# A change to a kernel

A Trainium2 kernel in raw Bass. Each change is traced through the code before it is run; then its result is given, and at the end why.

## The inputs

The reference program's inputs, by name, type and shape:

~~~text
x: float32 [16, 128, 256]
ctx_512: float32 [16, 128, 128]
itok_BxS2xS_0_7: int32 [16, 128, 128]
L0_attn_W_Q: float32 [16, 256, 64]
L0_attn_b_Q: float32 [16, 64]
L0_attn_W_K: float32 [16, 256, 64]
L0_attn_b_K: float32 [16, 64]
L0_attn_W_V: float32 [16, 256, 64]
L0_attn_b_V: float32 [16, 64]
L0_attn_W_O: float32 [16, 64, 256]
L0_attn_b_O: float32 [256]
L0_xattn_proj_in: float32 [8, 512, 256]
L0_xattn_proj_out: float32 [8, 256, 512]
L0_ffn_router_w: float32 [256, 16]
L0_ffn_wg_r: float32 [16, 256, 64]
L0_ffn_wu_r: float32 [16, 256, 64]
L0_ffn_wd_r: float32 [16, 64, 256]
L0_ffn_wg_s: float32 [2, 256, 128]
L0_ffn_wu_s: float32 [2, 256, 128]
L0_ffn_wd_s: float32 [2, 128, 256]
L1_attn_Wqkv: float32 [256, 768]
L1_attn_Wproj: float32 [256, 256]
L1_attn_bproj: float32 [256]
L1_xattn_Wq: float32 [256, 256]
L1_xattn_bq: float32 [256]
L1_xattn_Wk: float32 [128, 256]
L1_xattn_bk: float32 [256]
L1_xattn_Wv: float32 [128, 256]
L1_xattn_bv: float32 [256]
L1_xattn_Wo: float32 [256, 256]
L1_xattn_bo: float32 [256]
L1_ffn_gate_w: float32 [8, 256]
L1_ffn_gate_b: float32 [8]
L1_ffn_rms_w: float32 [8]
L1_ffn_w1: float32 [8, 256, 512]
L1_ffn_b1: float32 [8, 512]
L1_ffn_w2: float32 [8, 512, 256]
L1_ffn_b2: float32 [8, 256]
~~~

## The kernel

This version passes the check below. Parts that the changes do not touch are left out, as marked.

~~~python
import math
import concourse.bass as bass
from concourse import mybir
DT = mybir.dt
F32, F32R, BF16, I32 = DT.float32, DT.float32r, DT.bfloat16, DT.int32
ACT = mybir.ActivationFunctionType
ALU = mybir.AluOpType
AX = mybir.AxisListType
P = 128
B, S, D = 16, 128, 256
DC = D // P
GB = 4
NG = B // GB
GT = GB * S
H = 16
QH = 4
NQ = GB * H // QH
E_OUT, E_HID = 8, 512
HC = E_HID // P
R_N, R_MID, SH_HID = 16, 64, 256
FC = (SH_HID + R_N * R_MID) // P
SC = SH_HID // P
LN_EPS = 1e-5
NEG = -float(2 ** 30)
C1 = 1
HD = 16
# ... lines 27 to 29 left out
class Region:
    def __init__(self, nc, start, size):
        self.nc, self.start, self.at, self.end = nc, start, start, start + size
    def place(self, name, shape, dt):
        size = 1
        for n in shape[1:]:
            size *= n
        size = (size * (2 if dt == BF16 else 4) + 31) // 32 * 32
        t = self.nc.alloc_sbuf_tensor_at(name, shape, dt, offset=self.at)
        self.at += size
        assert self.at <= self.end, (name, self.at - self.start)
        return t
    def again(self):
        return Region(self.nc, self.start, self.end - self.start)
# ... lines 44 to 57 left out
def program(nc, x_in, ctxT_in, itokT_in, w_a1, w_e1i, w_e1o, w_ffn, w_a4, w_a5, w_e6i, w_e6o,
# ... lines 59 to 67 left out
    r2 = Region(nc, r1.end, nc.sbuf_usable_end - r1.end - 64)
    X = keep.place("X", [P, B, D], F32)
    raw = [keep.place(f"raw{i}", [P, RAW], F32) for i in range(2)]
    ident = keep.place("ident", [P, P], F32)
# ... lines 72 to 82 left out
    stats = keep.place("stats", [P, B, 6], F32)
    mv = keep.place("mv", [P, B, 2], F32)
    veps = keep.place("veps", [P, B], F32)
    rstd = keep.place("rstd", [P, B], F32)
    mhalf = keep.place("mhalf", [P, B], F32)
    ng = keep.place("ng", [P, B], F32)
# ... lines 89 to 93 left out
    ps = nc.alloc_psum_tensor("ps", [P, 8, GT], F32)
    def pair(region, name, shape):
        return region.place(name + "_h", shape, F32R), region.place(name + "_l", shape, F32R)
    wA1 = pair(r1, "wA1", [P, 8 * RAW])
    r1b = r1.again()
# ... lines 99 to 118 left out
    b2sum = r3b.place("b2sum", [P, D], F32)
# ... lines 120 to 136 left out
    stage_done = sem("stage_done")
    out_stored = sem("out_stored")
# ... lines 139 to 157 left out
    W = Stage()
# ... lines 159 to 213 left out
    def w_pool(pool):
        s = W.s
        for p in range(NP + 6):
# ... lines 217 to 223 left out
            if 0 <= p - 1 < NP:
                pool.wait_ge(s["rec_done"], p)
                for half in range(2):
                    own = W.Pr[:, (p - 1) % 3, half, :, :]
# ... lines 228 to 233 left out
    def w_tensor(pe, after):
        s = W.s
        def g_fill(F):
            if F >= 2:
                pe.wait_ge(s["g_evac"], F - 1)
            return ps[:, WG0 + F % 2, :]
        def transposed_x(G):
            pe.wait_ge(x_loaded[G // 2], 16)
            bank = g_fill(w_fill(G, "x"))
            for ch in range(DC):
                for j in range(GW):
                    at = (ch * GW + j) * S
                    last = nc.tensor.transpose(bank[:, at:at + S], X[:, GW * G + j, ch * P:(ch + 1) * P], ident[:, :])
            last.then_inc(s["g_full"], 1)
        def project(G, kind, j):
# ... lines 249 to 251 left out
            bank = g_fill(w_fill(G, kind, j))
# ... lines 253 to 260 left out
        def project_v(G, j):
            if G == 0 and j == 0:
                pe.wait_ge(prep_done, U_A1 + 6)
            bank = g_fill(w_fill(G, "v", j))
# ... lines 265 to 356 left out
    def w_scalar(act, after):
        s = W.s
        def x_hi(G):
            F = w_fill(G, "x")
# ... lines 361 to 400 left out
    def w_vector(v, link, extra, c2, after):
        s = W.s
        def fill(kind, i):
            G, j = i
            F = w_fill(G, kind, j)
            bank = ps[:, WG0 + F % 2, :]
# ... lines 407 to 433 left out
        def z_lo(p):
            v.wait_ge(s["zt_hi"], p + 1)
            own = slice(p % 2 * 4, p % 2 * 4 + 4)
# ... lines 437 to 457 left out
            nc.vector.tensor_scalar(veps[:, c:c + 1], mv[:, c, 1:2], LN_EPS, None, ALU.add).then_inc(s["ln_var"], 1)
# ... lines 459 to 500 left out
        v.wait_ge(s["x_done"], B)
    NU = 2 * NG * HC
    NG_STEPS = 13
    def mix_setup(tag, gelu, win, wout, first, pair0, per):
        c = Stage()
        c.gelu, c.win, c.wout = gelu, win, wout
# ... lines 507 to 510 left out
        c.hT = pair(m, tag + "hT", [P, HC, GT])
        if gelu:
            c.slots, c.slot0 = slots6, slots6[0]
            c.h32 = m.place(tag + "h32", [P, 2, GT], F32)
            c.lg = r3b.place(tag + "lg", [P, B, E_OUT], F32)
            c.ex = r3b.place(tag + "ex", [P, B, E_OUT], F32)
            c.t1 = r3b.place(tag + "t1", [P, B], F32)
            c.t2 = r3b.place(tag + "t2", [P, B], F32)
            c.b1 = r3b.place(tag + "b1", [P, 2, HC], F32)
        else:
            c.slots = [pair(m, f"{tag}w{i}", [P, 2 * RAW]) for i in range(2)]
# ... lines 522 to 528 stand in the diff
    def load_unit(sp, base, k, src, ncols):
        sp.wait_ge(prep_done, base + (k - 1))
        sp.dma_start(raw[k % 2][:, 0:ncols], src).then_inc(raw_loaded[k % 2], 16)
    def split_unit(v, base, k, w, ncols, on=nc.vector, quarter=None, whole=None):
        v.wait_ge(raw_loaded[k % 2], (base + (k - k % 2)) * 8 + 16)
        if quarter:
            cols_q, n = quarter
            on.tensor_scalar(raw[k % 2][:, 0:cols_q], raw[k % 2][:, 0:cols_q], 1 / 4.0, None, ALU.mult).then_inc(quartered, 1)
            v.wait_ge(quartered, n)
        on.tensor_scalar(w[0], raw[k % 2][:, 0:ncols], 1.0, None, ALU.mult).then_inc(split_hi, 1)
        v.wait_ge(split_hi, base + (k + 1))
        if whole is not None:
            n_whole = whole.shape[1]
            last = on.tensor_copy(whole, raw[k % 2][:, ncols - n_whole:ncols])
            if n_whole < ncols:
                last.then_inc(split_whole, 1)
                on.tensor_tensor(w[1][:, 0:ncols - n_whole], raw[k % 2][:, 0:ncols - n_whole], w[0][:, 0:ncols - n_whole].bitcast(F32),
                                 ALU.subtract).then_inc(split_whole, 1)
                v.wait_ge(split_whole, 2)
                v.sem_inc(prep_done, 1)
# ... lines 549 to 551 left out
        on.tensor_tensor(w[1], raw[k % 2][:, 0:ncols], w[0].bitcast(F32), ALU.subtract).then_inc(prep_done, 1)
    def cut(w, at, n):
        return [t[:, at:at + n] for t in w]
    def mix_sync(sp, c):
        with sp.Fori(0, E_OUT // 2) as i:
            base = i * c.per + c.pair0
            odd, even = i * 2 + 1, (i * 2 + 2) % E_OUT
            load_unit(sp, base, 0, c.win[bass.ds(odd, 1)].rearrange("a p n -> (a p) n"), RAW)
            load_unit(sp, base, 1, c.wout[bass.ds(odd, 1)].rearrange("a p n -> (a p) n"), RAW)
            if not c.gelu:
                for k in range(2):
                    load_unit(sp, base, 2 + k, w_ffn[:, bass.ds(i * (2 * FU) + k * FU, FU)], FU)
            load_unit(sp, base, c.per - 2, c.win[bass.ds(even, 1)].rearrange("a p n -> (a p) n"), RAW)
            load_unit(sp, base, c.per - 1, c.wout[bass.ds(even, 1)].rearrange("a p n -> (a p) n"), RAW)
    M_EARLY_X, M_EARLY = 6, 4
# ... lines 567 to 574 stand in the diff
                start.append(("l", NG - 1))
            start.append(("d", u - 2))
# ... lines 577 to 587 stand in the diff
        def transposed_x(k):
            g, ch = divmod(k, DC)
            if ch == 0:
                pe.wait_ge(*((N.s["x_done"], (NG + g + 1) * GB) if c.gelu else (W.s["x_done"], (g + 1) * GB)))
            if k == 0 and not c.gelu:
                pe.wait_ge(W.s["g_evac"], w_fill(NGW - 1, "v", 3) + 1)
            if c.gelu and k == 0:
                pe.wait_ge(N.s["g_evac"], n_filled(NGG - 1, NF - 1))
                pe.wait_ge(N.s["z_ready"], NSEQS - GB)
            if c.gelu and k in (4, 7):
                pe.wait_ge(c.s["lg_taken"], 2 if k == 4 else 3)
            pe.wait_ge(c.s["g_evac"], k + (2 if c.gelu and k < M_EARLY_X else 1))
            for j in range(GB):
                last = nc.tensor.transpose(ps[:, mix_x_bank(c, k), j * S:(j + 1) * S], X[:, g * GB + j, ch * P:(ch + 1) * P], ident[:, :])
            last.then_inc(c.s["g_full"], 1)
        def logits(g):
            pe.wait_ge(c.s["g_evac"], max(g + 1, 2) * DC + 2)
            if g > 0:
                pe.wait_ge(c.s["lg_taken"], g)
# ... lines 607 to 609 left out
            last.then_inc(c.s["logits"], 1)
        def up(i, u):
            e2, r = divmod(u, NG * HC)
            g, ch = divmod(r, HC)
            first = type(i) is int
            if first and ch == 0 and e2 == 0:
                pe.wait_ge(c.s["g_evac"], (g + 1) * DC + 2)
            if first and u < 2 and not c.gelu:
                pe.wait_ge(W.s["p_exp"], 2 * NP - 1 + u)
            if first and u == 0:
                pe.wait_ge(prep_done, c.first + 1)
            elif r == 0:
                pe.wait_ge(prep_done, i * c.per + (c.pair0 + 2 * e2))
            slot = c.slot0 if first and e2 == 0 else c.slots[e2]
            wh, wl = (t[:, 0:RAW].rearrange("p (k n) -> p k n", k=DC) for t in slot)
            pe.wait_ge(c.s["lo_ready"], i * NU + u + 1)
            for k in range(DC):
# ... lines 627 to 634 stand in the diff
            pe.wait_ge(c.s["lo_ready"], i * NU + u + 3)
            if ch == 0:
                pe.wait_ge(c.s["comb_done"], i * (2 * B) + GB * (q + 1))
            slot = c.slot0 if type(i) is int and e2 == 0 else c.slots[e2]
            wh, wl = (t[:, RAW:2 * RAW].rearrange("p (k n) -> p k n", k=HC) for t in slot)
            for j in range(GB):
                acc = ps[:, (2, 6)[q % 2] + j // 2, (j % 2) * D:(j % 2 + 1) * D]
# ... lines 642 to 651 stand in the diff
            elif kind in "ud":
# ... lines 653 to 663 stand in the diff
            if c.gelu and u == 0:
                act.wait_ge(c.s["b1_ready"], i + 1)
            act.wait_ge(c.s["u_full"], i * NU + u + 1)
            if c.gelu:
                bias = c.b1[:, e2, ch:ch + 1]
                nc.scalar.activation(c.h32[:, u % 2, :], ps[:, u % 2, :], ACT.Gelu, bias=bias)
                nc.scalar.activation(c.hT[0][:, ch, :], ps[:, u % 2, :], ACT.Gelu, bias=bias).then_inc(c.s["hi_ready"], 1)
            else:
                nc.scalar.activation(c.hT[0][:, ch, :], ps[:, u % 2, :], ACT.Relu).then_inc(c.s["hi_ready"], 1)
        def transposed_x(k):
            g, ch = divmod(k, DC)
            act.wait_ge(c.s["g_full"], k + 1)
            nc.scalar.activation(c.XT[0][:, g, ch, :], ps[:, mix_x_bank(c, k), :], ACT.Identity).then_inc(c.s["xt_hi"], 1)
        return {"x": transposed_x, "u": hidden}
    def mix_scalar(act, c, parts):
# ... lines 679 to 684 left out
        with act.Fori(1, E_OUT // 2) as i:
            for u in range(NU):
                hidden(i, u)
    def mix_pool(pool, c):
        if c.gelu:
            gate_root(pool, c, 1)
            pool.wait_ge(c.s["b2_step"], 4)
            pool.wait_ge(c.s["step"], NG_STEPS + 8)
# ... lines 693 to 700 stand in the diff
        own = slice(half * 8, half * 8 + 8)
        pool.wait_ge(c.s["step"], half * NG_STEPS + 4)
        nc.gpsimd.tensor_tensor(c.t2[:, own], c.t1[:, own], mhalf[:, own], ALU.pow).then_inc(c.s["rstd_ready"], 1)
    def gate_setup(pool, c):
        nc.gpsimd.memset(ebase[:, :, :], math.exp(2.0)).then_inc(c.s["b2_step"], 1)
        pool.wait_ge(b2_loaded, 16)
        for i, half in enumerate((4, 2)):
            nc.gpsimd.tensor_tensor(b2rows[:, 0:half, :], b2rows[:, 0:half, :], b2rows[:, half:2 * half, :],
                                    ALU.add).then_inc(c.s["b2_step"], 1)
            pool.wait_ge(c.s["b2_step"], 2 + i)
        nc.gpsimd.tensor_tensor(b2sum[:, :], b2rows[:, 0, :], b2rows[:, 1, :], ALU.add).then_inc(c.s["b2_step"], 1)
    def take_logits(v, c, g):
        v.wait_ge(c.s["logits"], g + 1)
        nc.vector.reduce_sum(c.ex[:, g * GB:(g + 1) * GB, :],
                             ps[:, 5, 0:GB * 2 * E_OUT].rearrange("p (b t e) -> p b e t", b=GB, t=2), AX.X).then_inc(c.s["lg_taken"], 1)
    def gate_scale(v, c, at, part):
        def step(ins):
            c.n[0] += 1
            ins.then_inc(c.s["step"], 1)
            v.wait_ge(c.s["step"], c.n[0])
        half = at // 2 if part == 2 and at >= 2 else at
        own = slice(at * GB, (at + 1) * GB) if part == 2 and at >= 2 else slice(at * 8, at * 8 + 8)
# ... lines 723 to 751 left out
        v.sem_inc(c.s["g_evac"], 2)
        v.sem_inc(c.s["lo_ready"], 2)
        v.sem_inc(c.s["comb_done"], (1 if c.gelu else 2) * GB)
    def mix_transposed_x(v, c, k):
        g, ch = divmod(k, DC)
        v.wait_ge(c.s["xt_hi"], k + 1)
        nc.vector.tensor_tensor(c.XT[1][:, g, ch, :], ps[:, mix_x_bank(c, k), :], c.XT[0][:, g, ch, :].bitcast(F32),
                                ALU.subtract).then_inc(c.s["g_evac"], 1)
    def mix_biases(c, i):
        if c.gelu:
            nc.vector.tensor_scalar(c.b1[:, :, :].rearrange("p a b -> p (a b)"), col_b1[:, bass.ds(i * (2 * HC), 2 * HC)],
                                    1.0, None, ALU.mult).then_inc(c.s["b1_ready"], 1)
    def mix_vector_parts(v, c):
        def hidden(i, u):
            ch = u % HC
            v.wait_ge(c.s["hi_ready"], i * NU + u + 1)
# ... lines 768 to 773 left out
        def weights(i, u):
# ... lines 775 to 777 left out
                split_unit(v, base, k, cut(c.slots[1], k * RAW, RAW), RAW)
            if u in (8, 12) and not c.gelu:
                k = (u - 8) // 4
                split_unit(v, base, 2 + k, [t[:, bass.ds(i * (2 * FU) + k * FU, FU)] for t in wF], FU)
            if u in (20, 24):
# ... lines 783 to 800 stand in the diff
                gate = ng[:, t:t + 1] if c.gelu else gates[:, t, bass.ds(i * 2 + e2, 1)]
                acc = ps[:, (2, 6)[q % 2] + j // 2, (j % 2) * D:(j % 2 + 1) * D]
                nc.vector.scalar_tensor_tensor(X[:, t, :], acc, gate, X[:, t, :], ALU.mult, ALU.add).then_inc(c.s["comb_done"], 1)
        def stats_of(g):
            seqs = range(g * GB, (g + 1) * GB)
            v.wait_ge(c.s["comb_done"], (E_OUT - 1) * B + (g + 1) * GB + 2 * GB)
            for t in seqs:
                n[0] += 1
                nc.vector.bn_stats(stats[:, t, :], X[:, t, :]).then_inc(c.s["step"], 1)
            v.wait_ge(c.s["step"], n[0])
            for t in seqs:
                n[0] += 1
                nc.vector.bn_aggr(mv[:, t, :], stats[:, t, :]).then_inc(c.s["step"], 1)
            v.wait_ge(c.s["step"], n[0])
            own = slice(g * GB, (g + 1) * GB)
            nc.vector.tensor_scalar(veps[:, own].unsqueeze(2), mv[:, own, 1:2], LN_EPS, None, ALU.add).then_inc(c.s["ln_var"], 1)
        def normalise(g):
            v.wait_ge(c.s["rstd_ready"], g + (3 if c.gelu else 1))
            for t in range(g * GB, (g + 1) * GB):
                nc.vector.tensor_scalar(X[:, t, :], X[:, t, :], mv[:, t, 0:1], rstd[:, t:t + 1],
                                        ALU.subtract, ALU.mult).then_inc(c.s["x_done"], 1)
        for kind, k in mix_order(c):
# ... lines 823 to 826 left out
                weights(0, k)
            elif kind == "w":
                weights(0, k)
            elif kind == "g":
# ... lines 831 to 864 stand in the diff
    F3.XT = pair(m, "f3XT", [P, DC, GT])
# ... lines 866 to 876 stand in the diff
    F3.mr = m.place("f3mr", [P, GB, R_N + 6], F32)
    F3.comb = m.place("f3comb", [P, GB, R_N], F32)
# ... lines 879 to 884 stand in the diff
    FG = 2 + FC - SC + DC
    LO_ROWS = 32
    F_LINKS = 19 + 2 * GB
    def ffn_order(first, last):
        order = [("l", 0), ("e", 0)]
        if not first:
            order.append(("a", 0))
        order.append(("r", 0))
        for c in range(FC + 1):
# ... lines 894 to 916 left out
    def ffn_evac(g, k):
        return g * FG + (DC + k + 3)
    FL, FT, FX = 0, 1, 2 + FC - SC
    def ffn_sync(sp):
        s = F3.s
        with sp.Fori(1, NG) as g:
            sp.wait_ge(s["xt_hi"], g * DC + C1)
            sp.dma_start(F3.Xs[:, :, :], X[:, bass.ds(g * GB, GB), :]).then_inc(s["xs_loaded"], 16)
    def ffn_selector_pool(pool):
        s = F3.s
        nc.gpsimd.memset(F3.sel32[:, :, :], 0.0).then_inc(s["sel_pool"], 1)
        pool.wait_ge(s["sel_pool"], 1)
        sel = F3.sel32[:, :, :].rearrange("e c (a m) -> e c a m", a=2)
        for n, row in enumerate((0, LO_ROWS)):
            nc.gpsimd.affine_select(out=sel, in_=sel, compare_op=ALU.not_equal, fill=1.0, base=-row,
                                    pattern=[[-2, FC - SC], [-1, 2], [0, R_MID]], channel_multiplier=1).then_inc(s["sel_pool"], 1)
            if n == 0:
                pool.wait_ge(s["sel_pool"], 2)
    def ffn_pool(pool):
        s = F3.s
        nc.gpsimd.memset(n_Km[0:6 * HD, :, :, :, :].bitcast(F32), 0.0).then_inc(zeroed, 1)
        nc.gpsimd.memset(n_V[:, :, :, :, :], 1.0).then_inc(zeroed, 1)
# ... lines 939 to 951 stand in the diff
            for part in range(2):
                at = (part * FC + c) * P
                for k in range(DC):
                    last = split3(nc, ps[:, 2 * part + c % 2, :], wgu[0][:, k, at:at + P], wgu[1][:, k, at:at + P],
                                  F3.XT[0][:, k, :], F3.XT[1][:, k, :], k == 0, k == DC - 1)
            last.then_inc(s["gu_full"], 1)
        def spread(g, c):
            bank = g_fill(g, c)
            if c == SC:
                pe.wait_ge(s["g_evac"], ffn_evac(g, FT))
            nc.tensor.matmul(bank, F3.sel[:, c - SC, :], F3.combT[:, :], start=True, stop=True).then_inc(s["g_full"], 1)
        def down(g, c):
            pe.wait_ge(s["h_ready"], g * FC + c + 1 + C1)
            if c == 0:
                pe.wait_ge(s["r_done"], g * GB + C1)
            for j in range(GB):
                acc = ps[:, 6 + j // 2, (j % 2) * D:(j % 2 + 1) * D]
                last = split3(nc, acc, F3.hT[0][:, c % 3, j * S:(j + 1) * S], F3.hT[1][:, c % 3, j * S:(j + 1) * S],
                              wd[0][:, c, :], wd[1][:, c, :], c == 0 and j % 2 == 0, c == FC - 1 and j % 2 == 1,
# ... lines 971 to 986 stand in the diff
            for j in range(GB):
                xh, xl = ([x[:, i, j * S:(j + 1) * S] for i in range(DC)] for x in F3.XT)
                last = router_products(nc, bank[:, j * 2 * R_N:(j + 1) * 2 * R_N], xh, xl, rw, R_N)
            last.then_inc(s["g_full"], 1)
        def gates_transposed(g):
            bank = g_fill(g, FT)
            pe.wait_ge(s["comb_ready"], g + 1)
            for j in range(GB):
                last = nc.tensor.transpose(bank[0:R_N, j * S:(j + 1) * S], F3.comb[:, j, :], ident[:, :])
            last.then_inc(s["g_full"], 1)
        def steps(g, order):
            for kind, c in order:
                if kind == "x":
                    transposed_x(g, c)
                elif kind == "l":
                    logits(g)
                elif kind == "u":
                    up(g, c)
                elif kind == "c":
                    gates_transposed(g)
                elif kind == "s":
                    spread(g, c)
# ... lines 1009 to 1016 stand in the diff
        act.sem_inc(s["sg_ready"], 2)
        act.sem_inc(s["xt_hi"], C1)
        def transposed_x(g, ch):
            act.wait_ge(s["g_full"], ffn_full(g, FX + ch))
            nc.scalar.activation(F3.XT[0][:, ch, :], ps[:, 4 + ch % 2, :], ACT.Identity).then_inc(s["xt_hi"], 1)
        def steps(g, order):
            for kind, c in order:
                if kind == "x":
                    transposed_x(g, c)
                elif kind == "e":
                    act.wait_ge(s["g_evac"], ffn_evac(g, FL))
                    nc.scalar.activation(F3.pr[:, :, 0:R_N], F3.lg[:, :, :], ACT.Exp).then_inc(s["soft_exp"], 1)
                elif kind == "u":
                    act.wait_ge(s["gu_full"], g * FC + c + 1)
                    nc.scalar.activation(F3.gs[:, c % 2, :], ps[:, c % 2, :], ACT.Silu).then_inc(s["sg_ready"], 1)
                elif kind == "h":
                    if c < SC:
                        act.wait_ge(s["t_done"], g * FC + c + 3)
                    else:
                        act.wait_ge(s["g_evac"], ffn_evac(g, c))
                    nc.scalar.activation(F3.hT[0][:, c % 3, :], F3.h32[:, c % 2, :], ACT.Identity).then_inc(s["hi_ready"], 1)
        for ch in range(DC):
            transposed_x(-1, ch)
        ffn_groups(act, steps)
    def ffn_selector(v):
        v.wait_ge(F3.s["sel_pool"], 3)
        nc.vector.tensor_copy(F3.sel[:, :, :], F3.sel32[:, :, :]).then_inc(F3.s["sel_ready"], 1)
    def ffn_transposed_x(v, g, ch):
        s = F3.s
        v.wait_ge(s["xt_hi"], (g + 1) * DC + ch + 1 + C1)
        nc.vector.tensor_tensor(F3.XT[1][:, ch, :], ps[:, 4 + ch % 2, :], F3.XT[0][:, ch, :].bitcast(F32),
                                ALU.subtract).then_inc(s["g_evac"], 1)
    def ffn_vector_start(v):
        s = F3.s
        v.sem_inc(s["g_evac"], 2)
# ... lines 1052 to 1063 stand in the diff
        def logits(g):
            v.wait_ge(s["g_full"], ffn_full(g, FL))
            lgp = ps[:, 4, 0:GB * 2 * R_N].rearrange("p (b t e) -> p b e t", b=GB, t=2)
            link(nc.vector.reduce_sum(F3.comb[:, :, :], lgp, AX.X))
            link(nc.vector.reduce_max(F3.t1[:, :], F3.comb[:, :, :], AX.X))
            nc.vector.tensor_tensor(F3.lg[:, :, :], F3.comb[:, :, :], over(F3.t1[:, :], R_N), ALU.subtract).then_inc(s["g_evac"], 1)
        def router(g):
            v.wait_ge(s["soft_exp"], g + 1)
            probs = F3.pr[:, :, 0:R_N]
# ... lines 1073 to 1085 left out
            nc.vector.tensor_tensor(F3.comb[:, :, :], F3.comb[:, :, :], over(F3.t2[:, :], R_N), ALU.mult).then_inc(s["comb_ready"], 1)
# ... lines 1087 to 1094 left out
                nc.vector.tensor_tensor(F3.h32[:, c % 2, :], F3.tt[:, c % 2, :], ps[:, 4 + c % 2, :], ALU.mult).then_inc(s["g_evac"], 1)
                v.wait_ge(s["g_evac"], ffn_evac(g, c))
        def gates_transposed(g):
            v.wait_ge(s["g_full"], ffn_full(g, FT))
            src = ps[0:R_N, 4 + FT % 2, :]
            hi, lo = F3.combT[0:R_N, :], F3.combT[LO_ROWS:LO_ROWS + R_N, :]
            link(nc.vector.tensor_copy(hi, src))
            nc.vector.tensor_tensor(lo, src, hi.bitcast(F32), ALU.subtract).then_inc(s["g_evac"], 1)
# ... lines 1103 to 1108 left out
        def norm_stats(g):
# ... lines 1110 to 1117 left out
            nc.vector.tensor_scalar(veps[:, 0:GB].unsqueeze(2), mv[:, 0:GB, 1:2], LN_EPS, None, ALU.add).then_inc(s["ln_var"], 1)
        def norm(g):
            v.wait_ge(s["rstd_ready"], g + 1)
            for j in range(GB):
                nc.vector.tensor_scalar(X[:, g * GB + j, :], F3.r[:, j, :], mv[:, j, 0:1], rstd[:, j:j + 1],
                                        ALU.subtract, ALU.mult).then_inc(s["x_done"], 1)
            v.wait_ge(s["x_done"], (g + 1) * GB)
        def steps(g, order):
            if type(g) is not int:
                link.begin(g, 1, F_LINKS)
            for kind, c in order:
                if kind == "x":
                    ffn_transposed_x(v, g, c)
                elif kind == "l":
                    logits(g)
                elif kind == "a":
# ... lines 1134 to 1141 stand in the diff
                        split_unit(v, U_A4, k, cut(wA4, at, n), n, quarter=(D, k + 1) if k < 2 else None, whole=None if k < 2 else wo4[:, (k - 2) * D:(k - 1) * D])
                elif kind == "c":
                    gates_transposed(g)
                elif kind == "h":
                    v.wait_ge(s["hi_ready"], g * FC + c + 1)
                    nc.vector.tensor_tensor(F3.hT[1][:, c % 3, :], F3.h32[:, c % 2, :], F3.hT[0][:, c % 3, :].bitcast(F32),
                                            ALU.subtract).then_inc(s["h_ready"], 1)
# ... lines 1149 to 1157 left out
        def last_norm():
            norm_stats(NG - 1)
            norm(NG - 1)
# ... lines 1161 to 1191 left out
    SB = (0, 1)
# ... lines 1193 to 1250 left out
    def n_sync(sp, beside):
# ... lines 1252 to 1256 left out
        def lay_keys(j, *only):
            for x in only or range(2):
                for t in range(3):
                    own = slice(HD * (3 * x + t), HD * (3 * x + t + 1))
                    lay(N.Km[:, :, x, :, :], j, own, N.Kc[t // 2], x, N.k_laid)
        def lay_queries(j, *only):
            for x in only or range(2):
                for t in range(3):
                    own = slice(HD * (3 * x + t), HD * (3 * x + t + 1))
# ... lines 1266 to 1337 left out
    def n_tensor(pe, after):
        s = N.s
        def g_fill(*f):
            F = n_place[f]
            if F >= 2:
                pe.wait_ge(*n_taken(n_ring[F - 2]))
            return n_bank(f)
        def transposed_x(G, ch):
            g = G % NG
            if ch == 0:
                if G < NG:
                    pe.wait_ge(F3.s["x_done"], (g + 1) * GB)
                else:
                    pe.wait_ge(s["x_done"], (g + 1) * GB)
            bank = g_fill("x", (G, ch))
            for j in range(GB):
                last = nc.tensor.transpose(bank[:, j * S:(j + 1) * S], X[:, g * GB + j, ch * P:(ch + 1) * P], ident[:, :])
            last.then_inc(s["g_full"], 1)
# ... lines 1356 to 1361 left out
        def project(G, kind, w, ch, xh, xl):
            bank = g_fill(kind, (G, ch))
# ... lines 1364 to 1367 left out
        def project_v(G, b):
            c = n_of(G)
            kh, kl = of_context(G) if c.cross else of_x(G)
            bank = g_fill("v", (G, b))
# ... lines 1372 to 1375 left out
        def scores(n):
# ... lines 1377 to 1384 left out
            bank = ps[:, SB[n % 2], :]
# ... lines 1386 to 1415 left out
        def back_z(B):
            pe.wait_ge(s["zr_ready"], B + 1)
            if ("zb", B) in n_place:
                bank = g_fill("zb", B)
            else:
                pe.wait_ge(s["g_evac"], n_filled(NGG - 1, NF - 1))
                pe.wait_ge(s["z_ready"], B)
                bank = n_bank(("zb", B))
# ... lines 1424 to 1538 left out
    def n_vector(v, link, beside, c6, after):
        s = N.s
        def lo_qk(G, kind, ch):
# ... lines 1542 to 1544 left out
            src = n_bank((kind, (G, ch)))
# ... lines 1546 to 1552 left out
        def value(G, b):
# ... lines 1554 to 1556 left out
            src = n_bank(("v", (G, b)))[:, 0:D].rearrange("p (h e) -> p h e", h=H)
# ... lines 1558 to 1623 left out
    class Link:
# ... lines 1625 to 1637 left out
        def end(self, beyond):
# ... lines 1639 to 1642 left out
    with block as block:
        @block.sync
        def _(sp):
            def load_x(g):
                own = slice(g * GB, (g + 1) * GB)
# ... lines 1648 to 1668 left out
            sp.wait_ge(stage_done, 2)
# ... lines 1670 to 1672 left out
            sp.wait_ge(stage_done, 3)
            def load_e6():
                load_unit(sp, U_E6, 0, w_e6i[0], RAW)
                load_unit(sp, U_E6, 1, w_e6o[0], RAW)
                load_ctx(sp, 0, N.ctxg[:, :], N.s["ctx_loaded"])
            def load_b2():
                sp.wait_ge(N.s["o_full"], NG * GB)
                sp.sem_inc(waited_sp, 1)
# ... lines 1681 to 1691 stand in the diff
            pool.wait_ge(consts_pool, 1)
            nc.gpsimd.affine_select(out=ident[:, :], in_=ident[:, :], compare_op=ALU.not_equal, fill=1.0, base=0,
                                    pattern=[[-1, P]], channel_multiplier=1).then_inc(consts_pool, 1)
            nc.gpsimd.memset(causal[:, :, :], 0.0).then_inc(consts_pool, 1)
            nc.gpsimd.memset(band[:, :, :], 0.0).then_inc(consts_pool, 1)
# ... lines 1697 to 1707 left out
            pool.wait_ge(stage_done, 1)
            ffn_selector_pool(pool)
            mix_pool(pool, M2)
            pool.wait_ge(stage_done, 2)
            ffn_pool(pool)
            pool.wait_ge(stage_done, 3)
            def split_a5(k):
                split_unit(pool, U_A5, k, cut(wA5, k * 768, 768), 768, nc.gpsimd, quarter=(2 * D, 3) if k == 0 else None,
# ... lines 1716 to 1718 left out
            n_pool(pool, {3: lambda: split_a5(0), 7: lambda: split_a5(1), 19: lambda: split_e6(0), 23: lambda: split_e6(1),
                          NQUADS - 11: lambda: gate_setup(pool, M6)})
            mix_pool(pool, M6)
        @block.tensor
        def _(pe):
# ... lines 1724 to 1731 stand in the diff
            n_tensor(pe, m6)
            mix_tensor(pe, M6, m6)
        @block.scalar
        def _(act):
            m2 = mix_scalar_parts(act, M2)
            w_scalar(act, m2)
            mix_scalar(act, M2, m2)
# ... lines 1739 to 1743 left out
        def _(v):
            link = Link(v)
            def constants():
                nc.vector.memset(mhalf[:, :], -0.5).then_inc(consts_dve, 1)
                v.wait_ge(consts_pool, 7)
                nc.vector.tensor_copy(identb[:, :], ident[:, :]).then_inc(consts_dve, 1)
                nc.vector.tensor_scalar(bq5[:, :], col_bq5, 1 / 4.0, None, ALU.mult).then_inc(consts_dve, 1)
# ... lines 1751 to 1755 left out
                for w, col in both:
                    nc.vector.tensor_tensor(w[:, :, 1, :], col, w[:, :, 0, :].bitcast(F32), ALU.subtract).then_inc(consts_dve, 1)
# ... lines 1758 to 1761 left out
            v.wait_ge(small_loaded, 48)
            w_vector_start(v)
            mix_vector_start(v, M2)
            m2 = mix_vector_parts(v, M2)
            w_vector(v, link, {("q", (0, 0)): lambda: split_a1(2), ("q", (0, 1)): lambda: split_a1(3), ("q", (0, 2)): constants,
# ... lines 1767 to 1779 stand in the diff
            n_vector(v, link, last_norm, M6, m6)
            v.sem_inc(M6.s["comb_done"], GB)
            v.sem_inc(stage_done, 1)
            mix_vector(v, M6, m6)
            v.sem_inc(stage_done, 1)
def kernel(**inputs):
# ... lines 1786 to 1808 left out
    down = [a[f"L0_ffn_wd_{n}"].reshape(-1, 256) for n in "sr"]
# ... lines 1810 to 1826 left out
    for name, v in x.items():
        v = np.ascontiguousarray(v)
        arrays[f"in_{name}"] = v
        args.append(nc.dram_tensor(f"in_{name}", v.shape, mb.dt.from_np(v.dtype), kind="ExternalInput").ap())
    args.append(nc.dram_tensor("out_0", (16, 128, 256), mb.dt.float32, kind="ExternalOutput").ap())
# ... lines 1832 to 1834 left out
~~~

## The check

Each version is built for the chip and then run in the instruction-level simulator with its race detector on. The run must end, and the outputs must be finite and agree with the reference within bounds. A version can fail by a data race, a semaphore race, a deadlock, NaN or inf, wrong values, a read of memory that it has not written, or a refusal by the build. The simulator fills memory that was never written with NaN and refuses most reads of bytes that still belong to an earlier tile.

## Change 1, to the kernel above

~~~diff
--- before.py
+++ after.py
@@ -522,7 +522,7 @@
             c.slot0 = [Region(nc, r1.start + at * KB, 8 * KB).place(f"{tag}w{at}", [P, 2 * RAW], F32R) for at in (8, 40)]
         c.end, c.n = m.at, [0]
         c.s = signals(tag, "g_full xt_hi g_evac u_full hi_ready lo_ready d_full comb_done ln_var rstd_ready x_done "
-                           "logits lg_taken ex_ready step b1_ready b2_step")
+                           "logits lg_taken ex_ready step b1_ready b2_step half_full")
         return c
     M2 = mix_setup("m2", False, w_e1i, w_e1o, U_E0, U_PAIR, 6)
     M6 = mix_setup("m6", True, w_e6i, w_e6o, U_E6, U_PAIR6, 4)
@@ -567,8 +567,8 @@
     def mix_order(c):
         start = [] if c.gelu else [("d", 0), ("d", 1)]
         beside = {6: [("g", (1, 0))], 8: [("g", (1, 1))], 13: [("g", (2, 2))], 17: [("g", (3, 2))]} if c.gelu else {}
-        for u in range(M_EARLY, NU + 2):
-            start += [("u", u)] if u < NU else []
+        for u in range(M_EARLY, NU):
+            start.append(("u", u))
             if u == M_EARLY:
                 start.append(("w", M_EARLY - 1))
             if c.gelu and u == 6:
@@ -577,11 +577,11 @@
             if u == 5:
                 start += [("x", 6), ("x", 7)]
             start += beside.get(u, [])
-            if u < NU and u % HC == 2 and u >= HC + 2 and (c.gelu or u != HC + 2):
+            if u % HC == 2 and u >= HC + 2 and (c.gelu or u != HC + 2):
                 start.append(("c", u // HC - 1))
             elif u == 2 * HC and not c.gelu:
                 start.append(("c", 0))
-        return start + [("c", 2 * NG - 1)]
+        return start
     def mix_x_bank(c, k):
         return 5 if c.gelu and k < M_EARLY_X else 4 + k % 2
     def mix_tensor_parts(pe, c):
@@ -627,8 +627,8 @@
                 last = split3(nc, ps[:, u % 2, :], wh[:, k, ch * P:(ch + 1) * P], wl[:, k, ch * P:(ch + 1) * P],
                               c.XT[0][:, g, k, :], c.XT[1][:, g, k, :], k == 0, k == DC - 1)
             last.then_inc(c.s["u_full"], 1)
-        def down(i, u):
-            e2 = u // (NG * HC)
+        def down(i, u, halves=False):
+            e2 = u // (NG * HC) % 2
             q, ch = divmod(u, HC)
             if type(i) is int and u == 0:
                 pe.wait_ge(prep_done, c.pair0)
@@ -642,10 +642,12 @@
                 last = split3(nc, acc, c.hT[0][:, ch, j * S:(j + 1) * S], c.hT[1][:, ch, j * S:(j + 1) * S],
                               wh[:, ch, :], wl[:, ch, :], ch == 0 and j % 2 == 0, ch == HC - 1 and j % 2 == 1,
                               skip_group_check=True)
-            if ch == HC - 1:
+                if halves and j % 2 == 1:
+                    last.then_inc(c.s["half_full"], 1)
+            if ch == HC - 1 and not halves:
                 last.then_inc(c.s["d_full"], 1)
         return {"x": transposed_x, "l": logits, "u": up, "d": down}
-    def mix_tensor(pe, c, parts):
+    def mix_tensor(pe, c, parts, between=None):
         for kind, k in mix_order(c):
             if kind in "xl":
                 parts[kind](k)
@@ -653,11 +655,14 @@
                 parts[kind](0, k)
         up, down = parts["u"], parts["d"]
         with pe.Fori(1, E_OUT // 2) as i:
-            for u in range(NU + 2):
-                if u < NU:
-                    up(i, u)
-                if u >= 2:
-                    down(i, u - 2)
+            for u in range(NU):
+                up(i, u)
+                down(i, u - 2)
+        i = E_OUT // 2
+        down(i, -2)
+        if between:
+            between()
+        down(i, -1, halves=c.gelu)
     def mix_scalar_parts(act, c):
         def hidden(i, u):
             e2, ch = u // (NG * HC), u % HC
@@ -693,8 +698,10 @@
             for g in range(2, NG):
                 own = slice(g * GB, (g + 1) * GB)
                 nc.gpsimd.tensor_tensor(c.ex[:, own, :], ebase[:, :, :], c.lg[:, own, :], ALU.pow).then_inc(c.s["ex_ready"], 1)
-        for g in range(NG):
-            own = slice(g * GB, (g + 1) * GB)
+        groups = [slice(g * GB, (g + 1) * GB) for g in range(NG)]
+        if c.gelu:
+            groups[NG - 1:] = [slice(B - GB, B - 2), slice(B - 2, B)]
+        for g, own in enumerate(groups):
             pool.wait_ge(c.s["ln_var"], g + 1)
             nc.gpsimd.tensor_tensor(rstd[:, own], veps[:, own], mhalf[:, own], ALU.pow).then_inc(c.s["rstd_ready"], 1)
     def gate_root(pool, c, half):
@@ -783,18 +790,20 @@
                 k = (u - 20) // 4
                 split_unit(v, base, c.per - 2 + k, cut(c.slots[0], k * RAW, RAW), RAW)
         return {"u": hidden, "w": weights}
-    def mix_vector(v, c, parts, beside=None, following=None):
+    def mix_vector(v, c, parts, beside=None, between=None):
         hidden, weights = parts["u"], parts["w"]
         n = c.n
+        def add_biases(g):
+            if g == 0:
+                v.wait_ge(c.s["b2_step"], 4)
+            for t in range(g * GB, (g + 1) * GB):
+                n[0] += 1
+                nc.vector.scalar_tensor_tensor(X[:, t, :], b2sum[:, :], ng[:, t:t + 1], X[:, t, :], ALU.mult, ALU.add).then_inc(c.s["step"], 1)
+            v.wait_ge(c.s["step"], n[0])
         def combine(i, q):
             e2, g = divmod(q, NG)
             if c.gelu and type(i) is int and i == 0 and e2 == 1:
-                if g == 0:
-                    v.wait_ge(c.s["b2_step"], 4)
-                for t in range(g * GB, (g + 1) * GB):
-                    n[0] += 1
-                    nc.vector.scalar_tensor_tensor(X[:, t, :], b2sum[:, :], ng[:, t:t + 1], X[:, t, :], ALU.mult, ALU.add).then_inc(c.s["step"], 1)
-                v.wait_ge(c.s["step"], n[0])
+                add_biases(g)
             v.wait_ge(c.s["d_full"], i * (2 * NG) + q + 1)
             for j in range(GB):
                 t = g * GB + j
@@ -831,34 +840,68 @@
                 gate_scale(v, c, *k)
             elif kind == "c":
                 combine(0, k)
+        if c.gelu:
+            add_biases(NG - 1)
         if beside:
             beside()
         with v.Fori(1, E_OUT // 2 - 1) as i:
             mix_biases(c, i)
             for u in range(NU):
                 hidden(i, u)
-                if u >= HC + 2 and u % HC == 2:
+                if u % HC == 2:
                     combine(i, u // HC - 1)
                 weights(i, u)
-            combine(i, 2 * NG - 1)
         i = E_OUT // 2 - 1
         mix_biases(c, i)
         for u in range(NU):
             hidden(i, u)
             q = u // HC - 1
-            if u >= HC + 2 and u % HC == 2:
+            if u % HC == 2:
                 combine(i, q)
                 if q >= NG:
                     stats_of(q - NG)
             if u % HC == 3 and q >= NG:
+                if between and u == NU - 1:
+                    between(0)
                 normalise(q - NG)
             weights(i, u)
-        combine(i, 2 * NG - 1)
-        stats_of(NG - 1)
-        if following:
-            following()
-        normalise(NG - 1)
-        v.wait_ge(c.s["x_done"], B)
+        if not c.gelu:
+            between(1)
+            combine(i, 2 * NG - 1)
+            def last_norm():
+                normalise(NG - 1)
+                v.wait_ge(c.s["x_done"], B)
+            return lambda: stats_of(NG - 1), last_norm
+        def of_half(h):
+            return range(B - GB + 2 * h, B - GB + 2 * h + 2)
+        def combine_half(h):
+            v.wait_ge(c.s["half_full"], h + 1)
+            for j, t in enumerate(of_half(h)):
+                nc.vector.scalar_tensor_tensor(X[:, t, :], ps[:, 6 + h, j * D:(j + 1) * D], ng[:, t:t + 1], X[:, t, :],
+                                               ALU.mult, ALU.add).then_inc(c.s["comb_done"], 1)
+        def stats_half(h):
+            v.wait_ge(c.s["comb_done"], E_OUT * B - GB + 2 * (h + 1) + 2 * GB)
+            for t in of_half(h):
+                n[0] += 1
+                nc.vector.bn_stats(stats[:, t, :], X[:, t, :]).then_inc(c.s["step"], 1)
+            v.wait_ge(c.s["step"], n[0])
+            for t in of_half(h):
+                n[0] += 1
+                nc.vector.bn_aggr(mv[:, t, :], stats[:, t, :]).then_inc(c.s["step"], 1)
+            v.wait_ge(c.s["step"], n[0])
+            own = slice(of_half(h).start, of_half(h).stop)
+            nc.vector.tensor_scalar(veps[:, own].unsqueeze(2), mv[:, own, 1:2], LN_EPS, None, ALU.add).then_inc(c.s["ln_var"], 1)
+        def normalise_half(h):
+            v.wait_ge(c.s["rstd_ready"], NG + 2 + h)
+            for t in of_half(h):
+                nc.vector.tensor_scalar(X[:, t, :], X[:, t, :], mv[:, t, 0:1], rstd[:, t:t + 1],
+                                        ALU.subtract, ALU.mult).then_inc(c.s["x_done"], 1)
+        combine_half(0)
+        stats_half(0)
+        combine_half(1)
+        stats_half(1)
+        normalise_half(0)
+        normalise_half(1)
     F3 = Stage()
     m = r2.again()
     F3.Xs = m.place("f3Xs", [P, GB, D], F32)
@@ -866,11 +909,6 @@
     F3.gs = m.place("f3gs", [P, 2, GT], F32)
     F3.tt = m.place("f3tt", [P, 2, GT], F32)
     F3.h32 = m.place("f3h32", [P, 2, GT], F32)
-    F3.hT = pair(m, "f3hT", [P, 3, GT])
-    F3.r = m.place("f3r", [P, GB, D], F32)
-    m2 = Region(nc, M2.end, r2.end - M2.end)
-    F3.sel32 = m2.place("f3sel32", [P, FC - SC, P], F32)
-    F3.sel = r1b.place("f3sel", [P, FC - SC, P], F32R)
     F3.combT = m.place("f3combT", [P, GT], F32R)
     F3.lg = m.place("f3lg", [P, GB, R_N], F32)
     F3.pr = m.place("f3pr", [P, GB, R_N + 6], F32)
@@ -879,6 +917,11 @@
     F3.top = m.place("f3top", [P, GB, 8], F32)
     F3.t1 = m.place("f3t1", [P, GB], F32)
     F3.t2 = m.place("f3t2", [P, GB], F32)
+    F3.hT = pair(m, "f3hT", [P, 3, GT])
+    F3.r = m.place("f3r", [P, GB, D], F32)
+    m2 = Region(nc, M2.end, r2.end - M2.end)
+    F3.sel32 = m2.place("f3sel32", [P, FC - SC, P], F32)
+    F3.sel = r1b.place("f3sel", [P, FC - SC, P], F32R)
     F3.s = signals("f3", "xs_loaded xt_hi g_full g_evac soft_exp comb_ready gu_full sg_ready t_done hi_ready h_ready "
                          "d_full r_done ln_var rstd_ready x_done sel_pool sel_ready")
     assert m.at <= n_at
@@ -939,13 +982,29 @@
         with pool.Fori(0, NG) as g:
             pool.wait_ge(s["ln_var"], g + 1)
             nc.gpsimd.tensor_tensor(rstd[:, 0:GB], veps[:, 0:GB], mhalf[:, 0:GB], ALU.pow).then_inc(s["rstd_ready"], 1)
+    def ffn_tensor_x(pe):
+        s = F3.s
+        def g_fill(g, k):
+            pe.wait_ge(s["g_evac"], ffn_evac(g, k - 2))
+            return ps[:, 4 + k % 2, :]
+        def transposed_x(g, ch):
+            src = X if type(g) is int and g in (-1, NG - 1) else F3.Xs
+            if src is F3.Xs:
+                pe.wait_ge(s["xs_loaded"], (g + 1) * 16)
+            elif g == NG - 1:
+                pe.wait_ge(s["x_done"], GB)
+            elif ch == 0:
+                pe.wait_ge(M2.s["x_done"], GB)
+            bank = g_fill(g, FX + ch)
+            for j in range(GB):
+                last = nc.tensor.transpose(bank[:, j * S:(j + 1) * S], src[:, j, ch * P:(ch + 1) * P], ident[:, :])
+            last.then_inc(s["g_full"], 1)
+        return g_fill, transposed_x
     def ffn_tensor(pe):
         s = F3.s
         wgu = [t[:, 0:2 * DC * FC * P].rearrange("p (k n) -> p k n", k=DC) for t in wF]
         wd = [t[:, 2 * DC * FC * P:].rearrange("p (k n) -> p k n", k=FC) for t in wF]
-        def g_fill(g, k):
-            pe.wait_ge(s["g_evac"], ffn_evac(g, k - 2))
-            return ps[:, 4 + k % 2, :]
+        g_fill, transposed_x = ffn_tensor_x(pe)
         def up(g, c):
             pe.wait_ge(s["sg_ready"], g * FC + c + 1)
             pe.wait_ge(s["t_done"], g * FC + c + 1)
@@ -971,16 +1030,6 @@
                               skip_group_check=True)
             if c == FC - 1:
                 last.then_inc(s["d_full"], 1)
-        def transposed_x(g, ch):
-            src = X if type(g) is int and g in (-1, NG - 1) else F3.Xs
-            if src is F3.Xs:
-                pe.wait_ge(s["xs_loaded"], (g + 1) * 16)
-            elif g == NG - 1:
-                pe.wait_ge(s["x_done"], GB)
-            bank = g_fill(g, FX + ch)
-            for j in range(GB):
-                last = nc.tensor.transpose(bank[:, j * S:(j + 1) * S], src[:, j, ch * P:(ch + 1) * P], ident[:, :])
-            last.then_inc(s["g_full"], 1)
         def logits(g):
             bank = g_fill(g, FL)
             pe.wait_ge(s["g_evac"], ffn_evac(g, -1))
@@ -1009,8 +1058,6 @@
                 elif kind == "d":
                     down(g, c)
         pe.wait_ge(s["sel_ready"], 1)
-        for ch in range(DC):
-            transposed_x(-1, ch)
         ffn_groups(pe, steps)
     def ffn_scalar(act):
         s = F3.s
@@ -1052,12 +1099,14 @@
         v.sem_inc(s["t_done"], 2)
         v.sem_inc(s["r_done"], C1)
         v.sem_inc(s["h_ready"], C1)
-        for ch in range(DC):
-            ffn_transposed_x(v, -1, ch)
-        nc.vector.memset(F3.combT[:, :].bitcast(F32), 0.0).then_inc(s["sel_ready"], 1)
-        nc.vector.memset(F3.pr[:, :, R_N:], -1.0).then_inc(s["sel_ready"], 1)
-        v.wait_ge(s["sel_ready"], 3)
-    def ffn_vector(v, link, following):
+    def ffn_vector_begin(v, ch):
+        s = F3.s
+        if ch == 0:
+            nc.vector.memset(F3.combT[:, :].bitcast(F32), 0.0).then_inc(s["sel_ready"], 1)
+            nc.vector.memset(F3.pr[:, :, R_N:], -1.0).then_inc(s["sel_ready"], 1)
+            v.wait_ge(s["sel_ready"], 3)
+        ffn_transposed_x(v, -1, ch)
+    def ffn_vector(v, link, of_mixture, following):
         s = F3.s
         def over(t, n):
             return t.unsqueeze(2).broadcast_to([P, GB, n])
@@ -1134,8 +1183,13 @@
                     residual(g - 1)
                 elif kind == "r":
                     router(g)
+                    if type(g) is int and g == 0:
+                        of_mixture[0]()
                 elif kind == "t":
                     product(g, c)
+                    if type(g) is int and g == 0 and c == 1:
+                        of_mixture[1]()
+                        v.sem_inc(stage_done, 1)
                     if type(g) is int and g == 0 and 4 <= c < 8:
                         k = c - 4
                         n, at = (768, k * 768) if k < 2 else (256, 1536 + (k - 2) * 256)
@@ -1681,11 +1735,10 @@
                 sp.dma_start(b2rows[:, :, :].rearrange("p e d -> p (e d)"), b2_in.partition_broadcast(P)).then_inc(b2_loaded, 16)
             n_sync(sp, {0: load_e6, NG + 1: load_b2})
             mix_sync(sp, M6)
-            for g in range(NG):
-                own = slice(g * GB, (g + 1) * GB)
-                sp.wait_ge(M6.s["x_done"], (g + 1) * GB)
+            for own in [slice(g * GB, (g + 1) * GB) for g in range(NG - 1)] + [slice(B - GB, B - 2), slice(B - 2, B)]:
+                sp.wait_ge(M6.s["x_done"], own.stop)
                 sp.dma_start(out[own].rearrange("b s d -> s b d"), X[:, own, :]).then_inc(out_stored, 16)
-            sp.wait_ge(out_stored, 16 * NG)
+            sp.wait_ge(out_stored, 16 * (NG + 1))
         @block.gpsimd
         def _(pool):
             nc.gpsimd.memset(ident[:, :], 0.0).then_inc(consts_pool, 1)
@@ -1724,8 +1777,8 @@
             pe.wait_ge(consts_pool, 2)
             m2 = mix_tensor_parts(pe, M2)
             w_tensor(pe, m2)
-            mix_tensor(pe, M2, m2)
-            pe.wait_ge(M2.s["x_done"], GB)
+            x_f3 = ffn_tensor_x(pe)[1]
+            mix_tensor(pe, M2, m2, lambda: (x_f3(-1, 0), x_f3(-1, 1)))
             ffn_tensor(pe)
             pe.wait_ge(zeroed, 2)
             m6 = mix_tensor_parts(pe, M6)
@@ -1767,13 +1820,12 @@
                                ("q", (0, 3)): lambda: split_a1(4), ("k", (0, 0)): lambda: split_a1(5),
                                ("k", (0, 2)): lambda: split_a1(6), ("v", (0, 0)): lambda: split_a1(7)}, M2, m2)
             v.sem_inc(stage_done, 1)
-            mix_vector(v, M2, m2, lambda: ffn_selector(v), lambda: ffn_vector_start(v))
-            v.sem_inc(stage_done, 1)
+            of_mixture = mix_vector(v, M2, m2, lambda: (ffn_selector(v), ffn_vector_start(v)), lambda ch: ffn_vector_begin(v, ch))
             def start_n():
                 v.wait_ge(F3.s["g_evac"], ffn_evac(NG - 1, FX + DC - 1))
                 for name in ("g_full", "xt_hi", "g_evac"):
                     v.sem_inc(N.s[name], DC)
-            last_norm = ffn_vector(v, link, start_n)
+            last_norm = ffn_vector(v, link, of_mixture, start_n)
             v.sem_inc(stage_done, 1)
             mix_vector_start(v, M6)
             m6 = mix_vector_parts(v, M6)
~~~

### Trace

1. Diff inventory.
- Signals gain `half_full`.
- `mix_order` stops at u = 31, so downs 30, 31 and combine 7 leave the prologue.
- `down` takes negative u, `e2 ... % 2` and `halves`. `mix_tensor` runs `down(i, u - 2)` for u = 0..31, then two trailing downs around `between` (PSUM banks 6, 7).
- `mix_pool` splits M6's last group in two.
- `mix_vector` splits out `add_biases`, starts combines at u = 2 with q = -1, and returns two closures for M2 or runs half-group code for M6.
- F3 places `hT` and `r` after the small tiles.
- `ffn_tensor_x` is split out. `ffn_vector_start` loses its memsets to `ffn_vector_begin`. `stage_done` 2 moves into FFN group 0.
- Output goes in five DMAs.

2. Does the rotated down loop keep its numbers? NU = 2*4*4 = 32.
- The prologue issues downs up to 29. At i = 1, u = 0 `down(1, -2)` gives `divmod(-2, 4)` = (-1, 2), `e2` = -1 % 2 = 1, so `slots[1]`, banks 6 and 7.
- Its wait is 32 - 2 + 3 = 33; `lo_ready` starts at 2, so 33 is hidden 30. `down(1, -1)` waits 34, hidden 31.
- `down(1, 0)` waits `comb_done` 32 + 4 = 36: 8 initial plus 7 combines * 4 = 36, so q = 6, the previous reader of banks 2 and 3, is done.
- The trailing `down(4, -2)` waits 129 of a final 130. With int i and `e2` = 1 it still picks `slots[1]`, and `u == 0` is false. The counts agree.

3. Vector side of the rotation.
- `combine(1, -1)` waits `d_full` 8 + 0 = 8, which `down(1, -1)` raises. PE issues that before `up(1, 2)`, and vector reaches it after `hidden(1, 2)`: no cycle.
- `divmod(-1, 4)` = (-1, 3): t = 12..15, and the gate column is `i * 2 - 1`, the odd expert of the previous pair. At i = 1 it is 1, at i = 3 it is 5.
- After the last loop M2 runs `combine(3, 7)`, waiting 32 and reading column 7.

4. Could `weights` overwrite `slots[1]` while the late `down(i, -1)` still reads it? Its first test is left out (lines 775 to 777). The prologue's one extra call, `("w", M_EARLY - 1)`, points to u = 3, and in the loop `combine(i, -1)` at u = 2 has waited on that down. The printed lines show no earlier split. As for `hT[ch 0]`, hidden(1, 0) waits `u_full` 33, and PE completes matmuls in order with down 28 issued before that up.

5. M6 biases: `add_biases` for g = 0..2 runs within q = 4..6; g = 3 follows the prologue. Formerly combine 7 was the prologue's final item, so the `step` order is unchanged. X[12..15] from combine 3 is settled: vector's `d_full` 7 wait implies PE passed `comb_done` 28, which needs 5 combines. The following `step` wait orders it ahead of `combine(1, -1)`.

6. M6 halves.
- In `down(4, -1, halves=True)` j = 1 ends bank 6 and j = 3 ends bank 7; the increments sit on those matmuls. Vector reads `ps[:, 6 + h, ...]` while PE writes the other bank.
- `comb_done`: 8 + 31*4 + 2 = 134, and the wait is 128 - 4 + 2 + 8 = 134; next 136.
- `rstd_ready`: two gate roots, three groups, then 6 and 7, matching `NG + 2 + h`. Pool waits `ln_var` 1..5, and vector supplies three plus two.
- Stores wait `x_done` 4, 8, 12, 14, 16, and the final wait is 16*5. The dropped vector wait on `x_done` is covered by those store waits.

7. Early F3 transposes on PE. FC = 10, FX = 10, FG = 12. `g_fill(-1, 10)` waits -12 + 2 + 8 + 3 = 1, the next 2; `ffn_vector_start` supplies 2 before the loop. Banks are 4 and 5, idle since M2's own transposes, whose evacuations the first ups waited for. X[0..3] is guarded by `M2.s["x_done"], GB`, raised at u = 23.

8. Deadlock at u = 31? `between(0)` waits `xt_hi` 2, needing scalar, needing `x_f3(-1, 0)`, needing `down(4, -2)`, needing hidden 30. Vector has already run hidden 31. `down(3, 28)` waits `comb_done` 128 = 8 + 30*4, met at u = 26. `between(1)` waits `xt_hi` 3, and `x_f3(-1, 1)` needs only the initial 2. Then `down(4, -1)` lets `combine(3, 7)` go. No loop is found. Lines 1739 to 1743 of the scalar body are left out.

9. F3 tiles over M2's memory.
- F3 offsets: Xs 0, XT 4096 to 12288, gs, tt, h32 to 24576, combT to 26624, small tiles to about 28032, then hT to about 40320, r to about 44416.
- M2's XT pair is 2 * 4*2*512*4 = 32768 bytes; its placement is in left-out lines just before `c.hT`. If it is first in the region, everything written early lies inside it.
- Its last reader is `up(3, 31)`. Vector's memsets follow hidden 31's `hi_ready` wait, and scalar's writes follow `g_full` from later PE work.
- F3.hT overlaps M2.hT; scalar's "h" waits `t_done` 3, which follows vector's `combine(3, 7)` and thus `d_full` 32. The reorder closes the hazard that the earlier start would open.

10. PSUM in FFN group 0.
- `logits(0)` waits `ffn_evac(0, -1)` = 4, both evacuations, so vector is past combine 6, whose completion `stats_of(2)` observed (`comb_done` 132). Banks 2 and 3 are therefore free for `up`; banks 0 and 1 are covered by `lo_ready` 130.
- For banks 6 and 7, FFN `down(0, 0)` has `r_done` already met, but waits `h_ready` 2. Vector raises that after `stats_of(3)` waited `comb_done` 136, all combines. Closed.

11. The deferred last group. `stats_of(3)` runs after the router, and `last_norm` at product c = 1. Pool is still inside M2's `mix_pool`, waiting `ln_var` 4, so it answers. Columns 12..15 of stats, mv, veps and rstd do not meet F3's 0..3. `stage_done` 2 follows the `x_done` B wait, so the Xs loads of groups 1..3 see finished X. The A4 splits at c >= 4 come after it.

12. `sel_ready`: selector 1, memsets to 3; PE waits 1, vector 3, all raised by vector in one order. `F3.pr` and `combT` are set before the exponent and the transposed gates.

13. Weighing. No count mismatched, and no cycle appeared. The riskiest new access is F3's early tiles over M2's live region, closed by vector's hidden 31 wait and the `d_full` 32 wait. Left-out placements and the left-out `weights` test remain the residual doubt. The forecast is a pass.

Verdict before the run: it passes the check (chance of passing: 85 in 100).

### Result

The version passed the check. It also gave the right result on a Trainium2 chip.

## Why change 1 passed

A near version failed with a data race:

~~~text
RaceCondition: Single-core race (core 0)
WRITE(f3combT_143) without proper synchronization with prior op READ(m2hT_h_114) which is DVE instruction #543, but this WRITE is only synchronized with DVE instructions through #542.
Prior Instruction I-13970 : DVE TensorScalarPtr wait:S[m2_hi_ready]>=31 out=[dt.float32r@m2hT_l_115_set+1024:[[2048, 128], [1, 512]]] in=[dt.float32@ps_set:[[4096, 128], [1, 512]], 0, dt.float32@m2hT_h_114_set+1024:[[2048, 128], [1, 512]]] op0=AluOpType.max reverse0=False op1=AluOpType.subtract reverse1=False apply_transpose=False is_tensor_scalar_addr=False is_scalar_tensor_tensor=True is_tensor_tensor_scan=False negate_second_output=False  update:S[m2_lo_ready]++1
[cut]
~~~

From that version to this one:

~~~diff
--- before.py
+++ after.py
@@ -910,9 +910,4 @@
     F3.tt = m.place("f3tt", [P, 2, GT], F32)
     F3.h32 = m.place("f3h32", [P, 2, GT], F32)
-    F3.hT = pair(m, "f3hT", [P, 3, GT])
-    F3.r = m.place("f3r", [P, GB, D], F32)
-    m2 = Region(nc, M2.end, r2.end - M2.end)
-    F3.sel32 = m2.place("f3sel32", [P, FC - SC, P], F32)
-    F3.sel = r1b.place("f3sel", [P, FC - SC, P], F32R)
     F3.combT = m.place("f3combT", [P, GT], F32R)
     F3.lg = m.place("f3lg", [P, GB, R_N], F32)
@@ -923,4 +918,9 @@
     F3.t1 = m.place("f3t1", [P, GB], F32)
     F3.t2 = m.place("f3t2", [P, GB], F32)
+    F3.hT = pair(m, "f3hT", [P, 3, GT])
+    F3.r = m.place("f3r", [P, GB, D], F32)
+    m2 = Region(nc, M2.end, r2.end - M2.end)
+    F3.sel32 = m2.place("f3sel32", [P, FC - SC, P], F32)
+    F3.sel = r1b.place("f3sel", [P, FC - SC, P], F32R)
     F3.s = signals("f3", "xs_loaded xt_hi g_full g_evac soft_exp comb_ready gu_full sg_ready t_done hi_ready h_ready "
                          "d_full r_done ln_var rstd_ready x_done sel_pool sel_ready")
@@ -1100,7 +1100,11 @@
         v.sem_inc(s["r_done"], C1)
         v.sem_inc(s["h_ready"], C1)
-        nc.vector.memset(F3.combT[:, :].bitcast(F32), 0.0).then_inc(s["sel_ready"], 1)
-        nc.vector.memset(F3.pr[:, :, R_N:], -1.0).then_inc(s["sel_ready"], 1)
-        v.wait_ge(s["sel_ready"], 3)
+    def ffn_vector_begin(v, ch):
+        s = F3.s
+        if ch == 0:
+            nc.vector.memset(F3.combT[:, :].bitcast(F32), 0.0).then_inc(s["sel_ready"], 1)
+            nc.vector.memset(F3.pr[:, :, R_N:], -1.0).then_inc(s["sel_ready"], 1)
+            v.wait_ge(s["sel_ready"], 3)
+        ffn_transposed_x(v, -1, ch)
     def ffn_vector(v, link, of_mixture, following):
         s = F3.s
@@ -1817,5 +1821,5 @@
                                ("k", (0, 2)): lambda: split_a1(6), ("v", (0, 0)): lambda: split_a1(7)}, M2, m2)
             v.sem_inc(stage_done, 1)
-            of_mixture = mix_vector(v, M2, m2, lambda: (ffn_selector(v), ffn_vector_start(v)), lambda ch: ffn_transposed_x(v, -1, ch))
+            of_mixture = mix_vector(v, M2, m2, lambda: (ffn_selector(v), ffn_vector_start(v)), lambda ch: ffn_vector_begin(v, ch))
             def start_n():
                 v.wait_ge(F3.s["g_evac"], ffn_evac(NG - 1, FX + DC - 1))
~~~

The place most likely to break was F3's early tiles over M2's live tiles. `F3.combT` must be zeroed before `gates_transposed`, and its bytes come from `m = r2.again()`.

In the near version `F3.hT` and `F3.r` came before it, so it began at 24576 + 12288 + 4096 = 40960. The message says those bytes are read as `m2hT_h`. The memset stood in `ffn_vector_start`, which runs right after the prologue. The prior instruction waits `S[m2_hi_ready]>=31`, so it is hidden(0, 30), #543, and the write was ordered only through #542. That ordering rule comes from the message.

Two edits cure it together. The new order puts `combT` at 24576 to 26624, likely inside M2's XT, whose placement is not printed. `ffn_vector_begin` delays the memset to `between(0)` at u = 31 of the last pair, after hidden(3, 31) waited `hi_ready` 128. That implies `u_full` 128, so `up(3, 31)` has finished with XT.

Likely neither edit suffices alone (not run). The late memset at the old address could meet `down(4, -2)`, which still reads `hT` ch 2. The early memset at the new address would likely destroy XT, which the loop's ups still read.

The trace in hindsight. Step 9 decided it: "Vector's memsets follow hidden 31's `hi_ready` wait", and the moved `F3.hT` is guarded by `t_done` 3 behind `combine(3, 7)`. The recounted values 33, 36, 129, 134, 136, 128 and 28032 agree with the code.

Step 9's placement of M2's XT was an open assumption, and step 4 rested on the left-out test in `weights`. Step 8 noted the left-out scalar lines, and step 10 depends on the partly left-out `ffn_order`. The pass shows that none of these hid a fault in the simulator, though it does not give XT's address, and the reported chip result gives no sign against them. The message confirms only that the old `combT` address overlapped `m2hT_h`.

To carry over. When a stage's start is moved ahead of the previous stage's last reads, add up the byte offsets of each tile written early, and check that its first write, memsets included, follows a wait which implies that the last reader of the old tile there is done.
